# A change to a kernel

A Trainium2 kernel in raw Bass. Each change is traced through the code before it is run; then its result is given, and at the end why.

## The inputs

From the reference program:

~~~python
kernel_name = 'mk_gnn_preln_d2_gnn_r32_1899d2'
~~~

The reference program's inputs, by name, type and shape:

~~~text
x: float32 [3125, 64]
src: int32 [103125]
dst: int32 [103125]
edge_weight: float32 [103125]
L0_gnn_W0: float32 [64, 64]
L0_gnn_b0: float32 [64]
L0_gnn_W1: float32 [64, 64]
L0_gnn_b1: float32 [64]
L1_gnn_W1: float32 [128, 128]
L1_gnn_b1: float32 [128]
L1_gnn_W2: float32 [128, 64]
L1_gnn_b2: float32 [64]
~~~

## The kernel

This version passes the check below. Parts that the changes do not touch are left out, as marked.

~~~python
import math
import concourse.bass as bass
from concourse import mybir
from contextlib import ExitStack
N = 3125
F = 64
HID = 128
E = 103125
PN = 125
NB = N // PN
TE = 128
GT = 16
GE = GT * TE
NG = -(-E // GE)
PAIRS = (NG - 1) // 2
AHEAD = 2
TILES = (NG + AHEAD) * GT
LAST = -(-(E - (NG - 1) * GE) // TE)
NS = 128
# ... lines 20 to 22 left out
DB = EB // 2
TURNS, TAIL = divmod(NG, 2)
CHUNKS = [range(b, min(b + CB, NB)) for b in range(0, NB, CB)]
W = 72
HW = W // 2
HR = 3 * HW
NV = -(-N // W)
NW = N + W
# ... lines 31 to 36 stand in the diff
MAXNORM = 1.0 - 0.004
ATANH_MAXNORM = math.atanh(MAXNORM)
ARENA = 30928
ARTANH = [1.0 / k for k in (13, 11, 9, 7, 5, 3)]
SMALL = 0.3
def gnn_kernel(nc, x, src_t, dst_t, w_t, w0T, b0, w1T, b1, W1, eb1, W2, eb2, out):
    f32, bf16, i32 = mybir.dt.float32, mybir.dt.bfloat16, mybir.dt.int32
    ALU = mybir.AluOpType
    ACT = mybir.ActivationFunctionType
    X = mybir.AxisListType.X
    ctx = ExitStack()
    with ctx:
        def sb(name, shape, dt=f32):
            return ctx.enter_context(nc.sbuf_tensor(name, shape, dt))
        def sem(name):
            return ctx.enter_context(nc.semaphore(name))
        xt_d = nc.dram_tensor("xt_table", (N, F), f32, kind="Internal").ap()
        p_d = nc.dram_tensor("p_table", (N, HID), f32, kind="Internal").ap()
        qf_d = nc.dram_tensor("q_full", (N, HID), f32, kind="Internal").ap()
        slot_d = nc.dram_tensor("slot_rows", (NG + AHEAD, 2 * EB * NS), bf16, kind="Internal").ap()
        a_d = nc.dram_tensor("adjacency", (NG, 128, NB * W), f32, kind="Internal").ap()
# ... lines 58 to 61 left out
        x_sb = sb("x_sb", [PN, NB, F])
        A = sb("A", [PN, NB, F])
# ... lines 64 to 66 left out
        B = Bw[0:PN, :].rearrange("p (b f) -> p b f", b=NB)
        C = Cw[0:PN, :].rearrange("p (b f) -> p b f", b=NB)
        HT = HTw[0:F + 1, 0:NB * PN].rearrange("f (b p) -> f b p", b=NB)
        aggTw = sb("aggTw", [128, NW])
        RT = sb("RT", [HID, NW])
        degree = RT[0:1, :]
# ... lines 73 to 77 left out
        W2_sb = sb("W2_sb", [HID, F])
# ... lines 79 to 83 left out
        ident2 = sb("ident2", [128, F])
        ones = sb("ones", [128, 128])
        onesb = sb("onesb", [128, 128], bf16)
        before = sb("before", [128, 128], bf16)
# ... lines 88 to 97 left out
        basef = sb("basef", [128, NG + AHEAD])
        tabi = sb("tabi", [1, NG + AHEAD], i32)
        flag = sb("flag", [128, 6])
# ... lines 101 to 107 left out
        slot_dst = sb("slot_dst", [128, NG + AHEAD, NB], bf16)
        slot_row = [sb(f"slot_row{k}", [2 * EB, NS], bf16) for k in range(2)]
# ... lines 110 to 118 left out
        S1 = [carve(GT * NS // 2, bf16).rearrange("p (s t) -> p s t", t=GT) for _ in range(2)]
# ... lines 120 to 131 left out
        rankT = carve(TILES // 2, bf16)
        slot_of = carve(NS * GT // 2, bf16).rearrange("p (s t) -> p s t", t=GT)
# ... lines 134 to 136 left out
        PQ = carve(NB * HID)[0:PN].rearrange("p (b h) -> p b h", h=HID)
        P3 = carve(NB * 3 * HID // 2, bf16, PN).rearrange("p (b c h) -> p b c h", c=3, h=HID)
# ... lines 139 to 146 left out
        OTs = [carve(NB * NS // 2, bf16, PN).rearrange("p (b s) -> p b s", s=NS) for _ in range(2)]
        Os = [carve(NB * W).rearrange("p (b w) -> p b w", w=W) for _ in range(2)]
        end = at[0]
        OTd = [[v.bitcast(bf16).rearrange("p (b s) -> p b s", s=NS) for v in pair] for pair in (
            (A[0:HR, :, :].rearrange("p b f -> p (b f)"), aggTw[0:HR, 0:NB * NS // 2]),
            (HTw[0:HR, 0:NB * NS // 2], HTw[0:HR, NB * NS // 2:NB * NS]))]
        src_bc, dst_bc = Bw[:, :].bitcast(bf16), Cw[0:112, :].bitcast(bf16)
        at[0] = early
        Q3 = carve(NB * 3 * HID // 2, bf16, PN).rearrange("p (b c h) -> p b c h", c=3, h=HID)
        RQ = carve(NB * HID, parts=PN).rearrange("p (b h) -> p b h", h=HID)
        assert at[0] <= end - NB * HID
        at[0] = end - NB * HID
        QF = carve(NB * HID, parts=PN).rearrange("p (b h) -> p b h", h=HID)
# ... lines 160 to 166 left out
        PS = ctx.enter_context(nc.psum_tensor("PS", [128, 4096], f32))
        MU = PS[0:PN, 0:NB * F].rearrange("p (b f) -> p b f", b=NB)
        def bank(n):
            return PS[:, 512 * n:512 * n + 512]
        prefix_ps = bank(0)[:, 0:GT * EB].rearrange("p (t b) -> p t b", b=EB)
        slots_ps = bank(1)[:, 0:FIELDS * EB].rearrange("p (f b) -> p f b", b=EB)
        agg_ps = bank(2)[:, 0:W]
        row_t_ps = bank(3)[0:2 * EB, 0:NS]
        agg2_ps = [bank(4 + k)[:, 0:W] for k in range(2)]
        cnt_ps = bank(3)[0:1, 0:W]
        blocks_ps = [bank(4 + c)[:, 0:len(bs) * W].rearrange("p (b w) -> p b w", w=W)
                     for c, bs in enumerate(CHUNKS)]
        any_ps = bank(6)[:, 0:W]
# ... lines 180 to 193 stand in the diff
        agg_cleared = sem("agg_cleared")
        square_asked, square_set = sem("square_asked"), sem("square_set")
        xt_set, xt_stored = sem("xt_set"), sem("xt_stored")
        p_ps, p_set, q_ps, q_set = sem("p_ps"), sem("p_set"), sem("q_ps"), sem("q_set")
        p_first, p_rest, p_second = sem("p_first"), sem("p_rest"), sem("p_second")
        q_first, q_read, q_second = sem("q_first"), sem("q_read"), sem("q_second")
        ht_quad = sem("ht_quad")
        p_stored, q3_set, q_stored = sem("p_stored"), sem("q3_set"), sem("q_stored")
        self_ps, self_set = sem("self_ps"), sem("self_set")
        fin_ps, fin_set, out_stored = sem("fin_ps"), sem("fin_set"), sem("out_stored")
        q_tail = sem("q_tail")
        begun = sem("begun")
        loop_sems = []
        def counts(name, n=1):
            made = [sem(f"{name}{i}") for i in range(n)]
            loop_sems.extend(made)
            return made if n > 1 else made[0]
        def nth(i):
            return i + 1 + PRIMED
        primed = sem("primed")
        bucket_set, field_set, prefix_done, rank_set, slot1_set, slots_done, slots_set = (
            counts(n) for n in ("bucket_set", "field_set", "prefix_done", "rank_set", "slot1_set", "slots_done",
# ... lines 216 to 220 left out
        a_stored = sem("a_stored")
        a_in = [sem(f"a_in{k}") for k in range(SECOND)]
# ... lines 223 to 225 left out
        bc_in = sem("bc_in")
        qs_in = [sem(f"qs_in{k}") for k in range(2)]
# ... lines 228 to 230 left out
        row_stored, p3_set = sem("row_stored"), sem("p3_set")
        any_idx, any_gathered, any_gathered_q = ([sem(f"{n}{i}") for i in range(3)] for n in (
# ... lines 233 to 236 left out
        qf_stored, any_cleared = sem("qf_stored"), sem("any_cleared")
# ... lines 238 to 243 left out
        def turns(eng, body):
# ... lines 245 to 249 left out
            if TAIL:
                body(NG - 1, 0)
        def is_last(g):
            return isinstance(g, int) and g == NG - 1
        def from_third(g):
            return not (isinstance(g, int) and g < 2)
        def second_groups(eng, body):
            whole = (NG - SECOND) // SECOND - 1
            first = NG - whole * SECOND
# ... lines 259 to 264 left out
        def window(eng, group):
            return eng.value_load(tabi[0:1, bass.ds(group, 1)], min_val=0, max_val=N - 1)
        def in_order(eng, stage):
            eng.wait_ge(table_set if stage == 0 else ranks_checked, 1)
            return eng.value_load(oki[0:1, stage:stage + 1], min_val=0, max_val=1)
        @block.sync
        def _(sp):
            sp.dma_start(x_sb[:, :, :], x.rearrange("(p b) f -> p b f", b=NB)).then_inc(x_in, 16)
# ... lines 273 to 282 left out
            sp.dma_start(W2_sb[:, :], W2[:, :]).then_inc(weights_in, 16)
            sp.wait_ge(consts_set, 15)
            sp.dma_start(q_d[N:NW, :], ZQ[:, :]).then_inc(q_tail, 16)
# ... lines 286 to 294 left out
            def store_rows(g, k):
                sp.wait_ge(row_set, nth(g))
                last = slot_d[bass.ds(g, 1), :]
                sp.dma_start(last.rearrange("g (b s) -> (g b) s", s=NS), slot_row[k][:, :])\
# ... lines 299 to 304 left out
            def any_indices(i):
                with sp.Fori(0, NG) as g:
                    sp.wait_ge(any_rows[i], nth(g - 1))
                    sp.dma_start(idx[0][:, :], src_t[:, bass.ds(g * GT, GT)]).then_inc(any_idx[i], 16)
            def store_table(l):
                sp.wait_ge(xt_set, l + 1)
                sp.dma_start(xt_d.rearrange("(p b) f -> p b f", b=NB), A[:, :, :]).then_inc(xt_stored, 16)
            fast = in_order(sp, 0)
            with sp.If(fast == 1):
# ... lines 314 to 317 left out
            fast = in_order(sp, 1)
            for l in range(2):
                with sp.If(fast == 0):
                    store_table(l)
                    any_indices(l)
                if l == 1:
                    with sp.If(fast == 1):
                        second_groups(sp, load_blocks)
            def by_sixteens(dest, source):
                return [(dest[ps], source[ps]) for ps in (slice(0, 112), slice(112, PN))]
            def load_rows(g):
                row = slot_d[bass.ds(g, 1), :].rearrange("g s -> (g s)")
                sp.wait_ge(s_source_set, nth(g - 1))
                sp.dma_start(src_bc, row[0:NB * NS].partition_broadcast(128)).then_inc(bc_in, 16)
                sp.wait_ge(s_spread_set, nth(g - 1))
                sp.dma_start(dst_bc, row[EB * NS:(EB + NB) * NS].partition_broadcast(112)).then_inc(bc_in, 16)
            sp.wait_ge(norm_in, 3)
            with sp.If(fast == 1):
                load_rows(0)
            with sp.If(fast == 0):
                sp.wait_ge(p_set, len(QUADS))
                for d, s in by_sixteens(p_d.rearrange("(p b) f -> p b f", b=NB), PQ):
                    sp.dma_start(d, s).then_inc(p_stored, 16)
                sp.wait_ge(q_set, len(QUADS))
# ... lines 342 to 350 left out
            def load_window(g, k):
                if from_third(g):
                    sp.wait_ge(s_t_done, nth(len(QUADS) * (g - 1) - 1))
# ... lines 354 to 357 left out
                    load_window(g + 1, 1 - k)
            with sp.If(fast == 1):
                sp.wait_ge(q3_set, len(QUADS))
                for d, s in by_sixteens(q_d[0:N, :].rearrange("(p b) f -> p (b f)", b=NB),
                                        Q3.rearrange("p b c f -> p (b c f)")):
                    sp.dma_start(d, s).then_inc(q_stored, 16)
                sp.wait_ge(q_stored, 32)
# ... lines 365 to 373 stand in the diff
            pool.memset(ones[:, :], 1.0).then_inc(consts_set, 1)
            pool.memset(ident[:, :], 0.0).then_inc(consts_set, 1)
            pool.iota(rampi[:, :], [[1, 128]], base=0, channel_multiplier=0).then_inc(consts_set, 1)
            pool.iota(colpi[:, :], [[0, 1]], base=0, channel_multiplier=1).then_inc(consts_set, 1)
            pool.iota(vtabi[:, :], [[W, NV]], base=0, channel_multiplier=0).then_inc(consts_set, 1)
            pool.memset(onesb[:, :], 1.0).then_inc(consts_set, 1)
            pool.memset(before[:, :], 1.0).then_inc(consts_set, 1)
# ... lines 381 to 395 left out
            pool.memset(aggTw[:, :], 0.0).then_inc(agg_cleared, 1)
            def any_gather(i, table, dest):
                with pool.Fori(0, NG) as g:
# ... lines 399 to 406 left out
                        pool.wait_ge(any_qidx[i], nth(g))
                        pool.sem_inc(begun, 1)
                        for t in range(GT):
                            pool.indirect_dma_start(GP[1][:, t, :], None, qf_d[:, :],
                                                    bass.IndirectOffsetOnAxis(ap=idx[1][:, t:t + 1], axis=0))\
                                .then_inc(any_gathered_q[i], 16)
            fast = in_order(pool, 1)
# ... lines 414 to 420 stand in the diff
                with pool.If(fast == 0):
                    pool.wait_ge(xt_stored, 16 * (l + 1))
                    any_gather(l, xt_d, G)
            with pool.If(fast == 0):
                pool.wait_ge(p_stored, 32)
                pool.wait_ge(qf_stored, 16)
                any_gather(2, p_d, GP[0])
        @block.scalar
        def _(sc):
            done = {"asked": 0, "answers": 0, "squares": 0}
            def answer(fn):
                done["asked"] += 1
                done["answers"] += 1
                sc.wait_ge(asked, done["asked"])
                nc.scalar.activation(ans[0:PN, :], arg[0:PN, :], fn).then_inc(answered, 1)
            def answer_tanh():
                answer(ACT.Sqrt)
                sc.wait_ge(answered, done["answers"])
                done["answers"] += 1
                nc.scalar.activation(arg[0:PN, :], ans[0:PN, :], ACT.Tanh).then_inc(answered, 1)
            def square(dst, source):
                done["squares"] += 1
                sc.wait_ge(square_asked, done["squares"])
                nc.scalar.activation(dst, source, ACT.Square).then_inc(square_set, 1)
            def copy_ht(e):
                for c, bs in enumerate(QUADS):
                    sc.wait_ge(ht_ps, len(QUADS) * e + c + 1)
                    ps = bank(c)[0:F, 0:PN * len(bs)].rearrange("f (b p) -> f b p", p=PN)
                    nc.scalar.activation(HT[0:F, bs[0]:bs[-1] + 1, :], ps, ACT.Copy).then_inc(ht_quad, 1)
            def take_slots(g, k):
                sc.wait_ge(slots_done, nth(g))
                sc.wait_ge(onehots_set, nth(g - 2))
# ... lines 453 to 457 left out
            def third_weights(g, k):
                sc.wait_ge(slots_set, nth(g))
                sc.wait_ge(dst1_set, nth(g))
                sc.wait_ge(blocks_done[-1], nth(g - 2))
                for bs in CHUNKS[1:]:
                    for b in bs:
                        last = nc.scalar.activation(WD[k][:, 2, b, :], OD[:, b, :], ACT.Copy, scale=third[k][:, b:b + 1])
                    last.then_inc(third_set, 1)
            def take_rows(g, k):
                sc.wait_ge(row_done, nth(g))
                sc.wait_ge(row_saved, nth(g - 2))
                nc.scalar.activation(slot_row[k][:, :], row_t_ps, ACT.Copy).then_inc(row_set, 1)
            def evict(g, k, n):
# ... lines 471 to 473 left out
                sc.wait_ge(saved, nth(g - 2))
                sc.wait_ge(applied, nth(g - 2))
                for c, bs in enumerate(CHUNKS):
                    sc.wait_ge(blocks_done[c], nth(g))
                    nc.scalar.activation(AB[k][:, bs[0]:bs[-1] + 1, :], blocks_ps[c], ACT.Copy)\
                        .then_inc(blocks_set[c], 1)
            answer(ACT.Sqrt)
            sc.wait_ge(primed, 1)
            sc.wait_ge(consts_set, 15)
# ... lines 483 to 485 left out
            for l in range(2):
                sc.wait_ge(mu_ps, l + 1)
                square(B[:, :, :], MU)
                answer_tanh()
                answer(ACT.Sqrt)
                answer(ACT.Ln)
                if l == 0:
                    fast = in_order(sc, 0)
                    with sc.If(fast == 1):
                        take_slots(0, 0)
                        take_rows(0, 0)
# ... lines 497 to 509 stand in the diff
                    answer_tanh()
            answer(ACT.Sqrt)
            copy_ht(1)
            def quad(table, c):
                return table[:, QUADS[c][0]:QUADS[c][-1] + 1]
            for c in range(len(QUADS)):
                sc.wait_ge(p_ps, c + 1)
                nc.scalar.activation(quad(PQ, c), pq_ps[c], ACT.Copy).then_inc(p_set, 1)
                sc.wait_ge(p_set, c + 1)
                nc.scalar.activation(quad(P3, c)[:, :, 0, :], quad(PQ, c), ACT.Copy).then_inc(p_first, 1)
            with sc.If(fast == 0):
                for c in range(len(QUADS)):
                    sc.wait_ge(q_ps, c + 1)
                    nc.scalar.activation(quad(QF, c), pq_ps[c], ACT.Copy).then_inc(q_set, 1)
                    sc.wait_ge(q_set, c + 1)
                    sc.sem_inc(q_read, 1)
            with sc.If(fast == 1):
                for c in range(len(QUADS) + 1):
                    if c < len(QUADS):
                        sc.wait_ge(q_ps, c + 1)
                        nc.scalar.activation(quad(Q3, c)[:, :, 0, :], pq_ps[c], ACT.Copy).then_inc(q_first, 1)
                        sc.wait_ge(p_rest, c + 1)
                        nc.scalar.activation(quad(P3, c)[:, :, 1, :], quad(RP, c), ACT.Copy).then_inc(p_second, 1)
                    if c:
                        sc.wait_ge(q_read, c)
                        nc.scalar.activation(quad(Q3, c - 1)[:, :, 1, :], quad(RQ, c - 1), ACT.Copy)\
                            .then_inc(q_second, 1)
            sc.wait_ge(self_ps, 1)
            for c in range(0, NB, 4):
                n = min(4, NB - c)
                ps = PS[:, 128 * c:128 * c + 500][:, 0:PN * n].rearrange("f (b p) -> f b p", b=n)
                last = nc.scalar.activation(RT[:, 0:N].rearrange("f (p b) -> f b p", b=NB)[:, c:c + n, :],
                                            ps, ACT.Relu)
            last.then_inc(self_set, 1)
            def relu(g, k):
                sc.wait_ge(s_sum_done, nth(g - 2))
                for q, bs in enumerate(QUADS):
                    sc.wait_ge(s_t_done, nth(len(QUADS) * g + q))
                    nc.scalar.activation(Hs[k][:, bs[0]:bs[-1] + 1, :], ts_ps[(k + q) % 2][:, 0:len(bs), :], ACT.Relu)\
                        .then_inc(s_relu_set, 1)
            with sc.If(fast == 1):
                sc.wait_ge(q_stored, 32)
                sc.wait_ge(p3_set, len(QUADS))
                turns(sc, relu)
        @block.vector
        def _(ve):
# ... lines 556 to 558 left out
            def link(ins):
                n_vec[0] += 1
                ins.then_inc(vec, 1)
                ve.wait_ge(vec, n_vec[0])
# ... lines 563 to 576 left out
            P_ = slice(0, PN)
            def row(i):
                return rows[P_, i, :]
            a_, s_ = arg[P_, :], ans[P_, :]
            SS, S, NX, ATN, T, Q_, Z, T1, T2, T3, AC, BC = range(12)
            def tt(o, i, j, op):
                link(ve.tensor_tensor(o, i, j, op))
# ... lines 584 to 595 left out
            def wide(r):
                return r.unsqueeze(2).broadcast_to([PN, NB, F])
            def layer_norm(dst, source):
                link(ve.tensor_reduce(row(T1), source, X, ALU.add))
                ts(row(T1), row(T1), 1.0 / F, ALU.mult)
                tt(dst, source, wide(row(T1)), ALU.subtract)
                tt(C[:, :, :], dst, dst, ALU.mult)
                link(ve.tensor_reduce(row(T2), C[:, :, :], X, ALU.add))
                ask(ve.tensor_scalar(a_, row(T2), 1.0 / F, 1e-5, ALU.mult, ALU.add))
                link(ve.reciprocal(row(T1), s_))
                link(ve.scalar_tensor_tensor(dst, dst, 0.0, wide(row(T1)), ALU.max, ALU.mult))
            def linear(l):
                y = yb[P_, l, :].unsqueeze(1).broadcast_to([PN, NB, F])
# ... lines 609 to 611 left out
                tt(C[:, :, :], MU, y, ALU.mult)
                ask_square()
                link(ve.tensor_reduce(row(Z), C[:, :, :], X, ALU.add))
                squares_ready()
                link(ve.tensor_reduce(row(Q_), B[:, :, :], X, ALU.add))
# ... lines 617 to 620 left out
                tt(row(T3), row(T), row(Z), ALU.mult)
# ... lines 622 to 630 left out
                tt(row(T2), row(BC), row(Z), ALU.mult)
# ... lines 632 to 655 left out
                tt(A[:, :, :], MU, wide(row(AC)), ALU.mult)
                tt(C[:, :, :], y, wide(row(BC)), ALU.mult)
                ve.tensor_tensor(A[:, :, :], A[:, :, :], C[:, :, :], ALU.add).then_inc(xt_set, 1)
            ve.memset(HT[F:F + 1, :, :], 1.0).then_inc(consts_set, 1)
# ... lines 660 to 666 left out
            ve.tensor_tensor(ident2[:, :], ident[:, 0:F], ident[:, F:2 * F], ALU.add)
            ve.tensor_copy(slot_of, rampb[:, 0:NS].unsqueeze(2).broadcast_to([128, NS, GT]))
            ve.tensor_copy(colp[:, :], colpi[:, :])
            link(ve.tensor_copy(vtab[:, :], vtabi[:, :]))
            for a in range(2):
                ts(halfp[:, 2 + a:3 + a], colp[:, :], float((a + 1) * HW), ALU.is_ge, -float(HW), ALU.mult)
            tt(halfp[:, 2:3], halfp[:, 2:3], halfp[:, 3:4], ALU.add)
            tt(halfp[:, 0:1], halfp[:, 2:3], colp[:, :], ALU.add)
            ts(halfp[:, 1:2], halfp[:, 0:1], float(HW), ALU.add)
# ... lines 676 to 681 left out
            link(ve.scalar_tensor_tensor(u[0], u[1], -float(NB), u[0], ALU.mult, ALU.add))
            ts(u[2], u[0], 0.0, ALU.is_lt)
            ts(u[3], u[0], float(NB), ALU.is_ge)
            tt(u[3], u[3], u[2], ALU.subtract)
            tt(u[1], u[1], u[3], ALU.add)
            link(ve.scalar_tensor_tensor(u[0], u[3], -float(NB), u[0], ALU.mult, ALU.add))
# ... lines 688 to 691 left out
            link(ve.tensor_scalar(basef[:, :], PS[:, 3584:3584 + NG + AHEAD], 0.0, None, ALU.max))
            tt(offT[:, :].rearrange("p (g t) -> p g t", t=GT), dstT[:, :].rearrange("p (g t) -> p g t", t=GT),
               basef[:, :].unsqueeze(2).broadcast_to([128, NG + AHEAD, GT]), ALU.subtract)
# ... lines 695 to 700 left out
            ts(u[2], offT[:, :], float(W), ALU.is_lt)
            link(ve.scalar_tensor_tensor(u[3], offT[:, :], 0.0, u[2], ALU.is_ge, ALU.mult))
            ve.tensor_reduce(flag[:, 0:1], u[3], X, ALU.add).then_inc(norm_in, 1)
            ve.wait_ge(base_ps, 2)
            link(ve.tensor_scalar(flag[:, 1:2], PS[:, 3072:3073], float(E), None, ALU.is_equal))
            link(ve.tensor_copy(oki[0:1, 0:1], flag[0:1, 1:2]))
            link(ve.memset(rankT, 0.0))
            ve.tensor_copy(tabi[0:1, :], basef[0:1, :]).then_inc(table_set, 1)
            ve.wait_ge(x_in, 16)
            layer_norm(A[:, :, :], x_sb[:, :, :])
            ve.wait_ge(vec, n_vec[0])
            ve.sem_inc(norm_in, 1)
            tt(C[:, :, :], A[:, :, :], A[:, :, :], ALU.mult)
            link(ve.tensor_reduce(row(SS), C[:, :, :], X, ALU.add))
# ... lines 715 to 720 left out
            link(ve.tensor_reduce(rows[P_, Q_, 0:2], ysq[P_, :, :], X, ALU.add))
            tanh_scale(row(T), row(NX), row(Q_))
            tt(yb[P_, :, :], yb[P_, :, :], rows[P_, T, 0:2].unsqueeze(2).broadcast_to([PN, 2, F]), ALU.mult)
            tt(ysq[P_, :, :], yb[P_, :, :], yb[P_, :, :], ALU.mult)
            link(ve.tensor_reduce(y2s[P_, :], ysq[P_, :, :], X, ALU.add))
# ... lines 726 to 728 left out
            def bucket_edges(g, k):
                ve.wait_ge(prefix_done, nth(g - 2))
                ve.wait_ge(field_set, nth(g - 2))
                nc.vector.tensor_tensor(BK[k].rearrange("p t (b d) -> p t b d", d=2), pairs(rampb[:, 0:EB], GT),
                                        bktT[:, bass.ds(g * GT, GT), :].unsqueeze(2).broadcast_to([128, GT, DB, 2]),
                                        ALU.is_equal).then_inc(bucket_set, 1)
# ... lines 735 to 742 left out
            def rank_edges(g):
                ve.wait_ge(prefix_done, nth(g))
                with nc.allow_low_precision(reason="a rank below 256 is exact"):
                    nc.vector.tensor_reduce(rankT[:, bass.ds(g * GT, GT)], prefix_ps, X, ALU.max).then_inc(rank_set, 1)
            def rank_onehots(g, k):
                ve.wait_ge(slots_done, nth(g - 2))
                ve.wait_ge(rank_set, nth(g))
                nc.vector.tensor_tensor(S1[k], slot_of,
                                        rankT[:, bass.ds(g * GT, GT)].unsqueeze(1).broadcast_to([128, NS, GT]),
                                        ALU.is_equal).then_inc(slot1_set, 1)
            def slot_destinations(g, k):
                ve.wait_ge(slots_set, nth(g))
                ve.wait_ge(third_set, nth(3 * g - 1))
                nc.vector.tensor_tensor(OD.rearrange("p b (w d) -> p b w d", d=2), pairs(ramp1b[:, :], NB),
                                        slots[k][:, 1, 0:NB, :].unsqueeze(2).broadcast_to([128, NB, HW, 2]),
                                        ALU.is_equal).then_inc(dst1_set, 1)
            def slot_sources(g, k):
                ve.wait_ge(blocks_done[-1], nth(g - 2))
                nc.vector.tensor_tensor(OS[k].rearrange("p b (n d) -> p b n d", d=2), pairs(rampb[:, :], NB),
                                        slots[k][:, 0, 0:NB, :].unsqueeze(2).broadcast_to([128, NB, 64, 2]),
                                        ALU.is_equal)
# ... lines 764 to 766 left out
                    last = nc.vector.tensor_tensor(
                        WD[k][:, c, 0:n].rearrange("p b (w d) -> p b w d", d=2),
                        OD[:, 0:n].rearrange("p b (w d) -> p b w d", d=2),
                        slots[k][:, 2 + c, 0:n, :].unsqueeze(2).broadcast_to([128, n, HW, 2]), ALU.mult)
                last.then_inc(onehots_set, 1)
            def add_sums(g):
                base = window(ve, g)
                ve.wait_ge(applied, nth(g))
# ... lines 775 to 780 stand in the diff
                    bucket_edges(g + 2, k)
                    edge_fields(g + 1, 1 - k)
                    rank_onehots(g + 1, 1 - k)
                    slot_destinations(g, k)
                    slot_sources(g, k)
                    slot_weights(g, k)
                    if not (isinstance(g, int) and g < 2):
                        add_sums(g - 2)
                bucket_edges(0, 0)
                bucket_edges(1, 1)
                rank_edges(0)
                edge_fields(0, 0)
                rank_onehots(0, 0)
                for g in range(3):
                    body(g, g % 2)
# ... lines 796 to 807 stand in the diff
                    nc.vector.tensor_copy(offb[k], offT[:, bass.ds(g * GT, GT)].unsqueeze(2)
                                          .broadcast_to([128, GT, 2])).then_inc(cdloc_set, 1)
                    ve.wait_ge(cdloc_set, nth(g))
                    ve.wait_ge(counted, nth(g - 2))
                    shape = [128, GT, HW, 2]
                    nc.vector.tensor_tensor(OC[k].rearrange("p t (w d) -> p t w d", d=2),
                                            rampb[:, 0:W].rearrange("p (w d) -> p w d", d=2).unsqueeze(1)
                                            .broadcast_to(shape),
                                            offb[k].unsqueeze(2).broadcast_to(shape),
                                            ALU.is_equal).then_inc(cone_set, 1)
# ... lines 818 to 820 left out
                    win = aggTw[:, bass.ds(base, W)]
                    nc.vector.tensor_tensor(win, win, agg2_ps[k], ALU.add).then_inc(added2, 1)
                    ve.wait_ge(counted, nth(g))
                    win = degree[:, bass.ds(base, W)]
                    nc.vector.tensor_tensor(win, win, cnt_ps, ALU.add).then_inc(added2, 1)
                second_groups(ve, body)
                ve.wait_ge(added2, 2 * NG + PRIMED)
            def any_order(i):
                dest = RT if i == 2 else aggTw[0:F, :]
                source = any_ps if i == 2 else any_ps[0:F, :]
                if i < 2:
# ... lines 832 to 838 stand in the diff
                    ve.wait_ge(any_cleared, 3 * (i + 1))
                with ve.Fori(0, NG) as g:
                    cols = bass.ds(g * GT, GT)
                    if i == 2:
                        ve.wait_ge(any_rows[i], nth(g - 1))
                        nc.vector.tensor_scalar(idx[1][:, :], dstT[:, cols], 0.0, None, ALU.max)\
                            .then_inc(any_qidx[i], 1)
# ... lines 846 to 855 left out
                    with ve.Fori(0, NV) as v:
# ... lines 857 to 862 left out
                        for t in range(GT):
                            last = nc.vector.tensor_scalar(O0[:, t, :], ramp[:, 0:W], dloc[0][:, t:t + 1],
                                                           None, ALU.is_equal)
                        last.then_inc(any_onehot[i], 1)
                        ve.wait_ge(any_sum[i], nth(n))
                        ve.wait_ge(any_added[i], nth(n - 1))
                        if i < 2:
                            win = degree[:, bass.ds(v * W, W)]
                            nc.vector.tensor_tensor(win, win, any_ps[F:F + 1, :], ALU.add)
# ... lines 872 to 882 stand in the diff
                ve.sem_inc(sums_set, 1)
                ve.wait_ge(rows_ps, l + 1)
                ask_square()
                squares_ready()
                link(ve.tensor_reduce(row(Q_), B[:, :, :], X, ALU.add))
                clamp_scale(row(S), row(Q_))
                if l == 1:
                    link(ve.scalar_tensor_tensor(C[:, :, :], sums_ps[l], 0.0, B[:, :, :], ALU.is_gt, ALU.mult))
                    link(ve.tensor_reduce(row(SS), C[:, :, :], X, ALU.add))
                    tt(row(T), row(S), row(S), ALU.mult)
                    tt(row(SS), row(SS), row(T), ALU.mult)
                    tanh_scale(row(T), row(NX), row(SS))
                    tt(row(S), row(S), row(T), ALU.mult)
            for l in range(2):
                linear(l)
                if l == 0:
                    fast = in_order(ve, 0)
                    with ve.If(fast == 1):
# ... lines 901 to 907 stand in the diff
                        ve.wait_ge(xt_set, 2)
                        ve.wait_ge(agg_cleared, 3)
                        second_layer()
                with ve.If(fast == 0):
                    any_order(l)
                act_scales(l)
            link(ve.scalar_tensor_tensor(A[:, :, :], sums_ps[1], 0.0, wide(row(S)), ALU.max, ALU.mult))
            tt(x_sb[:, :, :], x_sb[:, :, :], A[:, :, :], ALU.add)
            layer_norm(A[:, :, :], x_sb[:, :, :])
            ve.sem_inc(norm_in, 1)
            ve.wait_ge(counts_ps, 1)
            link(ve.tensor_copy(row(Z), PS[0:PN, 3584:3584 + NB]))
            ts(row(Z), row(Z), 1.0, ALU.add, 1.0, ALU.max)
            link(ve.reciprocal(row(Z), row(Z)))
            tt(x_sb[:, :, :], x_sb[:, :, :], b2b[P_, :].unsqueeze(1).broadcast_to([PN, NB, F]), ALU.add)
            link(ve.memset(RT[:, N:NW], 0.0))
            def quad(table, c):
                return table[:, QUADS[c][0]:QUADS[c][-1] + 1]
            with ve.If(fast == 1):
                for c in range(len(QUADS)):
# ... lines 928 to 930 left out
                for c in range(len(QUADS) + 1):
                    if c < len(QUADS):
# ... lines 933 to 942 left out
                ve.wait_ge(p3_set, len(QUADS))
                ve.wait_ge(q3_set, len(QUADS))
            with ve.If(fast == 0):
                ve.wait_ge(self_set, 1)
            def spread_onehots(g, k):
                ve.wait_ge(bc_in, 32 * (g + 1))
                if from_third(g):
                    ve.wait_ge(s_t_done, nth(len(QUADS) * (g - 1) - 1))
                nc.vector.tensor_scalar(OTs[k].rearrange("p b s -> p (b s)"), src_bc[0:PN, :], colp[0:PN, :], None,
                                        ALU.is_equal).then_inc(s_source_set, 1)
                for a in range(2):
                    last = nc.vector.tensor_scalar(OTd[k][a].rearrange("p b s -> p (b s)"), dst_bc[0:HR, :],
                                                   halfp[0:HR, 2 + a:3 + a], None, ALU.is_equal)
                last.then_inc(s_spread_set, 1)
            def sum_onehots(g, k):
                ve.wait_ge(s_sum_done, nth(g - 2))
                nc.vector.tensor_tensor(Os[k], ramp[:, 1:1 + W].unsqueeze(1).broadcast_to([128, NB, W]),
                                        slot_dst[:, bass.ds(g, 1), :].rearrange("p g b -> p (g b)")
                                        .unsqueeze(2).broadcast_to([128, NB, W]),
                                        ALU.is_equal).then_inc(s_onehot_set, 1)
            def add_messages(g):
# ... lines 964 to 966 left out
                win = RT[:, bass.ds(base, W)]
# ... lines 968 to 974 left out
            with ve.If(fast == 1):
                spread_onehots(0, 0)
                sum_onehots(0, 0)
                ve.wait_ge(self_set, 1)
                ve.wait_ge(q_stored, 32)
                turns(ve, add_step)
                add_messages(NG - 2)
                add_messages(NG - 1)
                ve.wait_ge(rt_added, nth(NG - 1))
# ... lines 984 to 996 stand in the diff
                        last = nc.tensor.transpose(bank(c)[0:F, PN * i:PN * i + PN], A[:, b, :], ident[0:PN, 0:PN])
                    last.then_inc(ht_ps, 1)
            def product(weights, by_quad):
                for c, bs in enumerate(QUADS):
# ... lines 1001 to 1007 stand in the diff
            pe.wait_ge(vec, 1)
            mm(PS[:, 3584:3584 + NG + AHEAD], ones[0:1, :], dstT[0:1, :].rearrange("p (g t) -> p g t", t=GT)[:, :, 0],
               start=True, stop=True).then_inc(base_ps, 1)
            pe.wait_ge(norm_in, 1)
            mm(PS[:, 3072:3073], ones[:, :], flag[:, 0:1], start=True, stop=True).then_inc(base_ps, 1)
            pe.wait_ge(norm_in, 2)
            pe.wait_ge(table_set, 1)
# ... lines 1015 to 1017 left out
            def prefix(g, k):
                pe.wait_ge(bucket_set, nth(g))
                pe.wait_ge(rank_set, nth(g - 1))
                mm(prefix_ps, before[:, :], BK[k], start=True, stop=False)
                mm(prefix_ps, minus, onesb[0:1, 0:EB].unsqueeze(1).broadcast_to([1, GT, EB]), start=False, stop=False)
                for d in range(1, GT):
                    last = mm(prefix_ps[:, d:GT, :], onesb[:, :], BK[k][:, 0:GT - d, :], start=False,
                              stop=(d == GT - 1))
                last.then_inc(prefix_done, 1)
            def fill_slots(g, k):
# ... lines 1028 to 1030 left out
                for t in range(GT):
                    last = mm(slots_ps, S1[k][:, :, t], GF[k][:, t, :, :], start=(t == 0), stop=(t == GT - 1))
                last.then_inc(slots_done, 1)
            def blocks(g, k):
                pe.wait_ge(onehots_set, nth(g))
                for c, bs in enumerate(CHUNKS):
# ... lines 1037 to 1039 left out
                    for i, b in enumerate(bs):
                        for part in range(3):
                            last = mm(blocks_ps[c][:, i, :], OS[k][:, b, :], WD[k][:, part, b, :],
                                      start=(part == 0), stop=(part == 2))
                    last.then_inc(blocks_done[c], 1)
            def slot_rows(g, k):
                pe.wait_ge(slots_set, nth(g))
                pe.wait_ge(row_set, nth(g - 1))
                mm(row_t_ps, slots[k][:, 0:2, :, 0].rearrange("p f b -> p (f b)"), identb[:, :], start=True, stop=True)\
                    .then_inc(row_done, 1)
            def apply(done, sums, adjacency):
                for b in range(NB):
                    half = slice(F * (b % 2), F * (b % 2) + F)
                    last = mm(sums[half, :], A[:, b, :], adjacency[0:PN, b, :], start=(b < 2), stop=(b >= NB - 2))
                last.then_inc(done, 1)
            def first_apply(g, k):
# ... lines 1056 to 1061 stand in the diff
                if not (isinstance(g, int) and g == 0):
                    first_apply(g - 1, 1 - k)
                slot_rows(g + 1, 1 - k)
                blocks(g, k)
            def second_body(g, blocks_at, n, k):
                pe.wait_ge(a_in[blocks_at], 16 * (n + 1))
                if not (isinstance(g, int) and g < 2):
                    pe.wait_ge(added2, 2 * g - 3 + PRIMED)
# ... lines 1070 to 1072 left out
                for t in range(GT):
                    last = mm(cnt_ps, onesb[:, 0:1], OC[k][:, t, :], start=(t == 0), stop=(t == GT - 1))
                last.then_inc(counted, 1)
            def any_order(i):
                with pe.Fori(0, NG) as g:
                    with pe.Fori(0, NV) as v:
# ... lines 1079 to 1082 left out
                        for t in range(GT):
                            last = mm(any_ps if i == 2 else any_ps[0:F + 1, :],
                                      H0[:, t, :] if i == 2 else M[:, t, :], O0[:, t, :],
                                      start=(t == 0), stop=(t == GT - 1))
                        last.then_inc(any_sum[i], 1)
            for l in range(2):
                if l == 0:
                    fast = in_order(pe, 0)
                    with pe.If(fast == 1):
                        prefix(0, 0)
                        prefix(1, 1)
                        fill_slots(0, 0)
# ... lines 1095 to 1104 stand in the diff
                        pe.wait_ge(xt_set, 2)
                        second_groups(pe, second_body)
                with pe.If(fast == 0):
                    any_order(l)
# ... lines 1109 to 1123 stand in the diff
                          ones[0:1, 0:1], start=True, stop=True)
            last.then_inc(counts_ps, 1)
            pe.wait_ge(norm_in, 3)
            transposes()
            for c, bs in enumerate(QUADS):
                pe.wait_ge(ht_quad, len(QUADS) + c + 1)
                for i, b in enumerate(bs):
                    last = mm(pq_ps[c][:, i, :], HT[0:F, b, :], W1a[:, :], start=True, stop=True)
                last.then_inc(p_ps, 1)
            for c, bs in enumerate(QUADS):
                pe.wait_ge(p_set, c + 1)
                for i, b in enumerate(bs):
                    last = mm(pq_ps[c][:, i, :], HT[:, b, :], W1b[:, :], start=True, stop=True)
                last.then_inc(q_ps, 1)
            for c, bs in enumerate(QUADS):
                pe.wait_ge(q_read, c + 1)
                o = bank(c)[:, 0:PN * len(bs)]
                last = mm(o, W1ab[:, :], HT[:, bs[0]:bs[-1] + 1, :].rearrange("f b p -> f (b p)"),
# ... lines 1142 to 1144 left out
            halves = (slice(0, F), slice(F, HID))
            def spread(g, k):
                pe.wait_ge(s_spread_set, nth(g))
                pe.wait_ge(qs_in[k], 24 * (g - k) + 48)
                for q, bs in enumerate(QUADS):
                    pe.wait_ge(s_relu_set, nth(len(QUADS) * g + q - 2))
                    for e, b in enumerate(bs):
                        ps = ts_ps[(k + q) % 2][:, e, :]
                        for part in range(3):
                            mm(ps, OTs[k][:, b, :], P3[:, b, part, :], start=(part == 0), stop=False)
                        for a in range(2):
                            last = mm(ps, OTd[k][a][:, b, :], qs[k][:, a, :], start=False, stop=(a == 1))
                    last.then_inc(s_t_done, 1)
            def sum_messages(g, k):
# ... lines 1159 to 1161 left out
                for q, bs in enumerate(QUADS):
                    pe.wait_ge(s_relu_set, nth(len(QUADS) * g + q))
                    for b in bs:
                        for half in halves:
                            last = mm(rs_ps[half, :], Hs[k][:, b, half], Os[k][:, b, :], start=(b == 0),
                                      stop=(b == NB - 1))
                last.then_inc(s_sum_done, 1)
            def sum_step(g, k):
                if not is_last(g):
                    spread(g + 1, 1 - k)
                sum_messages(g, k)
            with pe.If(fast == 1):
                pe.wait_ge(p3_set, len(QUADS))
                spread(0, 0)
                turns(pe, sum_step)
# ... lines 1177 to 1186 stand in the diff
    from concourse.bass_utils import run_bass_kernel_spmd as run
    def tiles(a, fill):
        flat = np.concatenate([np.asarray(a), np.full(TILES * TE - E, fill, np.asarray(a).dtype)])
        return np.ascontiguousarray(flat.reshape(TILES, TE).T)
    given = [
        ("x", inputs["x"]), ("src", tiles(inputs["src"], 0)), ("dst", tiles(inputs["dst"], -1)),
        ("weight", tiles(inputs["edge_weight"], 0)),
        ("w0T", np.asarray(inputs["L0_gnn_W0"]).T), ("b0", inputs["L0_gnn_b0"]),
# ... lines 1195 to 1204 left out
    args.append(nc.dram_tensor("out", (N, F), mybir.dt.float32, kind="ExternalOutput").ap())
# ... lines 1206 to 1208 left out
~~~

## The check

Each version is built for the chip and then run in the instruction-level simulator with its race detector on. The run must end, and the outputs must be finite and agree with the reference within bounds. A version can fail by a data race, a semaphore race, a deadlock, NaN or inf, wrong values, a read of memory that it has not written, or a refusal by the build. The simulator fills memory that was never written with NaN and refuses most reads of bytes that still belong to an earlier tile.

## Change 1, to the kernel above

~~~diff
--- before.py
+++ after.py
@@ -31,6 +31,7 @@
 SECOND = 6
 PRIMED = 2
 QUADS = [range(b, min(b + 4, NB)) for b in range(0, NB, 4)]
+EIGHTS = [range(b, min(b + 8, NB)) for b in range(0, NB, 8)]
 OWN = 2048.0
 assert OWN >= GE
 MIN_NORM = 1e-15
@@ -180,14 +181,16 @@
         rs_ps = bank(7)[:, 0:W]
         pq_ps = [bank(c)[0:PN, :].rearrange("p (b h) -> p b h", h=HID)[:, 0:len(bs), :] for c, bs in enumerate(QUADS)]
         ts_ps = [bank(4 + i).rearrange("p (b h) -> p b h", h=HID) for i in range(2)]
-        fold_ps = [bank(c)[0:F, :] for c in range(7)]
+        fold_ps = [bank((4, 5, 6, 0, 1, 2, 3)[c])[0:F, :] for c in range(7)]
+        FOLDS = [(c, min(500, N - c)) for c in range(0, N, 500)]
+        ranks_flag_ps = bank(1)[:, 300:301]
         sums_ps = [PS[0:PN, o:o + NB * F].rearrange("p (b f) -> p b f", b=NB) for o in (2048, 2048 - F)]
         edges_in, x_in, weights_in = sem("edges_in"), sem("x_in"), sem("weights_in")
         consts_set = sem("consts_set")
         vec = sem("vec")
         asked, answered = sem("asked"), sem("answered")
         base_ps, table_set = sem("base_ps"), sem("table_set")
-        ranks_set, ranks_ps, ranks_checked = sem("ranks_set"), sem("ranks_ps"), sem("ranks_checked")
+        ranks_max, ranks_set, ranks_ps, ranks_checked = sem("ranks_max"), sem("ranks_set"), sem("ranks_ps"), sem("ranks_checked")
         norm_in, ht_ps, ht_set, mu_ps = sem("norm_in"), sem("ht_ps"), sem("ht_set"), sem("mu_ps")
         folded_ps = sem("folded_ps")
         sums_set, rows_ps, counts_ps = sem("sums_set"), sem("rows_ps"), sem("counts_ps")
@@ -365,9 +368,11 @@
                 sp.wait_ge(q_tail, 16)
                 load_window(0, 0)
                 turns(sp, load_next)
-            sp.wait_ge(fin_set, 1)
-            sp.dma_start(out.rearrange("(p b) f -> p b f", b=NB), A[:, :, :]).then_inc(out_stored, 16)
-            sp.wait_ge(out_stored, 16)
+            for n, b in ((2, slice(0, 16)), (len(EIGHTS), slice(16, NB))):
+                sp.wait_ge(fin_set, n)
+                for d, s in by_sixteens(out.rearrange("(p b) f -> p b f", b=NB)[:, b, :], A[:, b, :]):
+                    sp.dma_start(d, s).then_inc(out_stored, 16)
+            sp.wait_ge(out_stored, 64)
             sp.wait_ge(q_tail, 16)
         @block.gpsimd
         def _(pool):
@@ -414,7 +419,7 @@
             for l in range(2):
                 if l == 1:
                     with pool.If(fast == 1):
-                        pool.wait_ge(folded_ps, 1)
+                        pool.wait_ge(folded_ps, len(FOLDS))
                         pool.wait_ge(rows_ps, 1)
                         pool.memset(degree, 0.0).then_inc(agg_cleared, 1)
                         pool.memset(aggTw[:, :], 0.0).then_inc(agg_cleared, 1)
@@ -497,13 +502,11 @@
                         groups(sc, evict)
                     fast = in_order(sc, 1)
                 if l == 0:
-                    sc.wait_ge(folded_ps, 1)
-                    for c in range(0, N, 500):
-                        n = min(500, N - c)
-                        last = nc.scalar.activation(HT[0:F, :, c // NB:(c + n) // NB],
-                                                    fold_ps[c // 500][:, 0:n].rearrange("f (p b) -> f b p", b=NB),
-                                                    ACT.Relu)
-                    last.then_inc(ht_set, 1)
+                    for i, (c, n) in enumerate(FOLDS):
+                        sc.wait_ge(folded_ps, i + 1)
+                        nc.scalar.activation(HT[0:F, :, c // NB:(c + n) // NB],
+                                             fold_ps[i][:, 0:n].rearrange("f (p b) -> f b p", b=NB),
+                                             ACT.Relu).then_inc(ht_set, 1)
                 square(B[:, :, :], sums_ps[l])
                 answer(ACT.Sqrt)
                 if l == 1:
@@ -775,6 +778,10 @@
                 ve.wait_ge(added, nth(g - 1))
                 win = aggTw[:, bass.ds(base, W)]
                 nc.vector.tensor_tensor(win, win, agg_ps, ALU.add).then_inc(added, 1)
+            def ask_ranks():
+                ve.tensor_reduce(flag[:, 2:3], rankT, X, ALU.max).then_inc(ranks_max, 1)
+                ve.wait_ge(ranks_max, 1)
+                ve.tensor_scalar(flag[:, 3:4], flag[:, 2:3], float(NS - 1), None, ALU.is_le).then_inc(ranks_set, 1)
             def first_layer():
                 def body(g, k):
                     rank_edges(g + 1)
@@ -796,12 +803,13 @@
                 with ve.Fori(0, PAIRS - 1) as j:
                     body(2 * j + 3, 1)
                     body(2 * j + 4, 0)
+                ve.wait_ge(rank_set, nth(NG))
+                ask_ranks()
                 add_sums(NG - 2)
                 add_sums(NG - 1)
                 ve.wait_ge(added, nth(NG - 1))
                 ve.wait_ge(prefix_done, nth(NG - 1 + AHEAD))
                 ve.wait_ge(slots_done, nth(NG))
-                ve.wait_ge(rank_set, nth(NG))
             def second_layer():
                 def body(g, _, n, k):
                     ve.wait_ge(cone_set, nth(g - 2))
@@ -832,7 +840,7 @@
                     if i == 0:
                         ve.wait_ge(agg_cleared, 1)
                     else:
-                        ve.wait_ge(folded_ps, 1)
+                        ve.wait_ge(folded_ps, len(FOLDS))
                     ve.memset(aggTw[:, :], 0.0).then_inc(any_cleared, 1)
                     ve.memset(degree, 0.0).then_inc(any_cleared, 1)
                     ve.memset(M[:, :, F:F + 1], 1.0).then_inc(any_cleared, 1)
@@ -872,11 +880,9 @@
                         win = dest[:, bass.ds(v * W, W)]
                         nc.vector.tensor_tensor(win, win, source, ALU.add).then_inc(any_added[i], 1)
                 ve.wait_ge(any_added[i], nth(NG * NV - 1))
-            def check_ranks():
-                link(ve.tensor_reduce(flag[:, 2:3], rankT, X, ALU.max))
-                ve.tensor_scalar(flag[:, 3:4], flag[:, 2:3], float(NS - 1), None, ALU.is_le).then_inc(ranks_set, 1)
+            def answer_ranks():
                 ve.wait_ge(ranks_ps, 1)
-                link(ve.tensor_scalar(flag[:, 4:5], PS[:, 3072:3073], 128.0, None, ALU.is_equal))
+                link(ve.tensor_scalar(flag[:, 4:5], ranks_flag_ps, 128.0, None, ALU.is_equal))
                 link(ve.tensor_scalar(flag[:, 4:5], flag[:, 4:5], flag[:, 1:2], None, ALU.mult))
                 ve.tensor_copy(oki[0:1, 1:2], flag[0:1, 4:5]).then_inc(ranks_checked, 1)
             def act_scales(l):
@@ -901,7 +907,9 @@
                         ve.wait_ge(xt_set, 1)
                         ve.wait_ge(agg_cleared, 1)
                         first_layer()
-                    check_ranks()
+                    with ve.If(fast == 0):
+                        ask_ranks()
+                    answer_ranks()
                     fast = in_order(ve, 1)
                 else:
                     with ve.If(fast == 1):
@@ -984,13 +992,16 @@
             with ve.If(fast == 0):
                 any_order(2)
             ve.sem_inc(fin_ps, 1)
-            ve.wait_ge(fin_ps, 2)
-            tt(A[:, :, :], MU, wide(row(Z)), ALU.mult)
-            ve.tensor_tensor(A[:, :, :], A[:, :, :], x_sb[:, :, :], ALU.add).then_inc(fin_set, 1)
+            for c, bs in enumerate(EIGHTS):
+                b = slice(bs[0], bs[-1] + 1)
+                ve.wait_ge(fin_ps, c + 2)
+                tt(A[:, b, :], MU[:, b, :], wide(row(Z))[:, b, :], ALU.mult)
+                ve.tensor_tensor(A[:, b, :], A[:, b, :], x_sb[:, b, :], ALU.add).then_inc(fin_set, 1)
         @block.tensor
         def _(pe):
             mm = nc.tensor.matmul
             pe.wait_ge(primed, 1)
+            node_halves = (slice(0, F), slice(F, PN))
             def transposes():
                 for c, bs in enumerate(QUADS):
                     for i, b in enumerate(bs):
@@ -1001,7 +1012,8 @@
                     if by_quad:
                         pe.wait_ge(ht_quad, c + 1)
                     for b in bs:
-                        last = mm(MU[:, b, :], HT[0:F, b, :], weights, start=True, stop=True)
+                        for ps in node_halves:
+                            last = mm(MU[ps, b, :], HT[0:F, b, ps], weights, start=True, stop=True)
                 return last
             pe.wait_ge(edges_in, 48)
             pe.wait_ge(consts_set, 15)
@@ -1056,6 +1068,9 @@
                 pe.wait_ge(blocks_set[-1], nth(g))
                 pe.wait_ge(added, nth(g - 1))
                 apply(applied, agg_ps, AB[k])
+            def sum_flags():
+                pe.wait_ge(ranks_set, 1)
+                mm(ranks_flag_ps, ones[:, :], flag[:, 3:4], start=True, stop=True).then_inc(ranks_ps, 1)
             def first_body(g, k, n):
                 prefix(g + 2, k)
                 fill_slots(g + 1, 1 - k)
@@ -1095,10 +1110,11 @@
                         slot_rows(0, 0)
                         pe.wait_ge(xt_set, 1)
                         groups(pe, first_body)
+                        sum_flags()
                         first_apply(NG - 1, 0)
                         pe.wait_ge(row_set, nth(NG))
-                    pe.wait_ge(ranks_set, 1)
-                    mm(PS[:, 3072:3073], ones[:, :], flag[:, 3:4], start=True, stop=True).then_inc(ranks_ps, 1)
+                    with pe.If(fast == 0):
+                        sum_flags()
                     fast = in_order(pe, 1)
                 else:
                     with pe.If(fast == 1):
@@ -1109,15 +1125,16 @@
                 blocks = aggTw[:, 0:N].rearrange("f (p b) -> f b p", b=NB)
                 pe.wait_ge(sums_set, l + 1)
                 if l == 0:
-                    for c in range(0, N, 500):
-                        n = min(500, N - c)
-                        last = mm(fold_ps[c // 500][:, 0:n], ident2[:, :], aggTw[:, c:c + n], start=True, stop=True)
-                    last.then_inc(folded_ps, 1)
-                    pe.wait_ge(ht_set, 1)
+                    for i, (c, n) in enumerate(FOLDS):
+                        mm(fold_ps[i][:, 0:n], ident2[:, :], aggTw[:, c:c + n], start=True, stop=True)\
+                            .then_inc(folded_ps, 1)
+                    pe.wait_ge(ht_set, 3)
                 for b in range(NB):
-                    last = mm(sums_ps[l][:, b, :], blocks[:, b, :], ident2[:, :], start=True, stop=True)
+                    for ps in node_halves:
+                        last = mm(sums_ps[l][ps, b, :], blocks[:, b, ps], ident2[:, :], start=True, stop=True)
                 last.then_inc(rows_ps, 1)
                 if l == 0:
+                    pe.wait_ge(ht_set, len(FOLDS))
                     product(w1_sb[:, :], False).then_inc(mu_ps, 1)
             for b in range(NB):
                 last = mm(PS[0:PN, 3584 + b:3585 + b], degree[:, 0:N].rearrange("f (p b) -> f b p", b=NB)[:, b, :],
@@ -1177,10 +1194,12 @@
             with pe.If(fast == 0):
                 any_order(2)
             pe.wait_ge(fin_ps, 1)
-            for b in range(NB):
-                last = mm(MU[:, b, :], RT[:, 0:N].rearrange("f (p b) -> f b p", b=NB)[:, b, :], W2_sb[:, :],
-                          start=True, stop=True)
-            last.then_inc(fin_ps, 1)
+            for bs in EIGHTS:
+                for b in bs:
+                    for ps in node_halves:
+                        last = mm(MU[ps, b, :], RT[:, 0:N].rearrange("f (p b) -> f b p", b=NB)[:, b, ps], W2_sb[:, :],
+                                  start=True, stop=True)
+                last.then_inc(fin_ps, 1)
 def kernel(**inputs):
     import numpy as np
     import concourse.bacc as bacc
~~~

### Trace

**Step 1. Hunks in order.**
- `EIGHTS`: ranges 0-7, 8-15, 16-23, 24 (NB = 25).
- `fold_ps` goes to banks 4,5,6,0,1,2,3. `FOLDS` has 7 entries, the last (3000,125). `ranks_flag_ps` is bank 1, column 300. New semaphore `ranks_max`.
- sync: the output is stored in four DMAs behind `fin_set` 2 and 4; `out_stored` 64.
- gpsimd: `folded_ps` wait becomes 7.
- scalar: each fold waits `folded_ps` i+1 and increments `ht_set`.
- vector: `ask_ranks` is split off and moved ahead of the last `add_sums`; `answer_ranks` reads bank 1; the `rank_set` wait moves up; the final sum runs per eight.
- tensor: `node_halves` splits the MU and `sums_ps` matmuls; `sum_flags` moves before `first_apply(NG - 1, 0)`; folds signal singly; waits `ht_set` 3 and then 7; the final product signals per eight.

**Step 2. Fold banks.** Folds 0,1,2 occupy banks 4,5,6. `sums_ps[0]` spans columns 2048-3647, which is banks 4,5,6 and the start of 7. Can the row matmuls overwrite a fold still being read? `pe.wait_ge(ht_set, 3)` comes first, and each ACTIVATE increments only when complete, so banks 4-6 have been read. Folds 3-6 are in banks 0-3, disjoint from the rows. MU is columns 0-1599, banks 0-3, and `product(w1_sb...)` comes after `pe.wait_ge(ht_set, len(FOLDS))`, which is 7. That wait also covers all of HT. While ScalarE reads fold i, TensorE writes fold i+1 in another bank, so no collision occurs.

**Step 3. Earlier users of the fold banks.** In the ordered path TensorE has passed `blocks_set[-1]` in the last `first_apply` (banks 4-6) and `row_set` nth(51) (bank 3). VectorE's bank 0, 1 and 2 reads precede its `sums_set`, which TensorE awaits before folding. Fold 4 overwrites column 300 of bank 1, but `in_order(pe, 1)` already waits for `ranks_checked`, after `answer_ranks` read it. In the unordered path `any_ps` (bank 6) was read before `any_added`, also ahead of `sums_set`.

**Step 4. Readers of `folded_ps`.** GpSimd clears `degree` and `aggTw` after 7 folds and `rows_ps`; the fallback clear waits for 7 as well. Seven increments arrive, so neither hangs. `rows_ps` still orders the row matmuls' reads of `aggTw` before the gpsimd clear. In the fallback, layer 1 reaches that clear after VectorE's `rows_ps` wait in `act_scales(0)`.

**Step 5. Rank question, deadlock.** NG = 51. VectorE runs bodies 0,1,2 and then 24 pairs, 3 to 50. Body 50 does `rank_edges(51)`, giving 52 increments plus 2 primed = 54, and nth(51) = 54, so the moved wait is met. What does body 50 need from TensorE? It needs `prefix_done` nth(51), from body 49, and `applied` nth(48), given in TensorE body 49. TensorE body 50 needs `onehots_set` nth(50), also given in VectorE body 50. `ask_ranks` then needs no further matmul, so `sum_flags` is answered; TensorE goes on to `first_apply(50)`, and VectorE's `add_sums(49)` and `add_sums(50)` follow. There is no cycle.

**Step 6. Data of the question.** The reduce reads `rankT` after the `rank_set` wait. `flag[:, 2:3]` passes through `ranks_max`, so the same-engine read is not stale; the Trainium skill (VectorE) warns that the DRAIN alone would not make it safe. `link` is avoided here, so the static `n_vec` count does not depend on which branch runs. One branch of each pair runs, so `ranks_max`, `ranks_set` and `ranks_ps` each get one increment.

**Step 7. Bank 1 at `sum_flags`.** Could ScalarE still be reading `slots_ps` for group 51? TensorE body 50 calls `slot_rows(51, ...)`, which waits `slots_set` nth(51). The increment site in `take_slots` is left out; nothing printed places it before the last bank 1 read. The slot accumulation closed with `stop` at t = 15, and `start=True` for the flag clears bits only, so no open group loses its bits. `prefix_ps` is bank 0. VectorE reads column 300 after `ranks_ps`, and TensorE writes nothing but bank 2 before it waits for `ranks_checked`. In the fallback MU once covered bank 1, but its reads precede `xt_set` and hence, by `link` and queue order with completion waits in between, `ranks_set`: the last MU read is the linked `tt(A, MU, ...)`.

**Step 8. Half matmuls.** Outputs are partitions 0-63 and 64-124 (61 rows), start partitions 0 and 64, with matching `lhsT` columns `HT[0:F, b, ps]`. Is a 61-row output at 64 legal? The Trainium skill (TensorE) takes the column tile from the output's start partition, with 0/32/64/96 allowed, and 61 rows fit in the upper 64. Both use the same row group from partition 0, so no two row tiles write one bank. Each is a lone start/stop matmul, and the two halves clear different quadrants. `apply` already uses an output at 64 with fp32 operands. Every row 0-124 is written once, so values are unchanged.

**Step 9. First product with ScalarE copies.** Quad c's MU columns start at 256c: quad 2 reaches bank 1 behind `ht_quad` 3, and quad 6 reaches bank 3 behind 7. ScalarE is always copying a higher bank. The split does not alter this.

**Step 10. Final product.** Eight blocks × 64 columns = 512, exactly one bank. VectorE's `sem_inc` makes `fin_ps` 1; TensorE brings 2,3,4,5; VectorE waits 2,3,4,5. Reading bank 0 while TensorE writes bank 1 is clean, and the last trip handles b = 24 in bank 3. `wide(row(Z))[:, b, :]` slices [125,25,64] to match. The product in A passes through `link` before the add. A's alias as a one-hot buffer was last read by `spread` matmuls, earlier in TensorE's order than the increment to 2.

**Step 11. Stores.** `fin_set` 2 means b 0-15 are finished; 4 means b 16-24. The DMAs read A[:, 0:16] while VectorE writes other columns. `by_sixteens` is defined earlier in the same function and gives 112 and 13 partitions; four DMAs × 16 = 64, the full count awaited. The output pieces are disjoint and cover everything.

**Step 12. Weighing.** One semaphore is added; the full total cannot be formed from the printed lines. The riskiest new access is the row product over banks 4-6 while folds are still being read, closed by `pe.wait_ge(ht_set, 3)`; next is the bank 1 flag write, guarded by `slots_set` in `slot_rows`. No fault was followed to a failure, so the forecast is a pass.

Verdict before the run: it passes the check (chance of passing: 86 in 100).

### Result

The version passed the check. It also gave the right result on a Trainium2 chip.

## Why change 1 passed

A near version failed with a data race:

~~~text
PsumBankConflict: PSUM bank conflict (core 0): DVE READ(PS) and the earlier PE WRITE(PS) both use PSUM bank 0, partitions 0-31, and nothing orders them: the earlier instruction is PE instruction #18258 and engine DVE is only synchronized with PE instructions through #18251.
Prior Instruction I-6518 :  PE Matmult out=[dt.float32@PS_set+448:[[4096, 64], [1, 64]]] in=[dt.float32@W2_sb_set:[[64, 128], [1, 64]], dt.float32@RT_set+7:[[3197, 128], [25, 64]]] start_tensor_calc=True stop_tensor_calc=True tile_size=(128, 64) tile_position=(0, 0) 
[cut]
~~~

From that version to this one:

~~~diff
--- before.py
+++ after.py
@@ -32,4 +32,5 @@
 PRIMED = 2
 QUADS = [range(b, min(b + 4, NB)) for b in range(0, NB, 4)]
+EIGHTS = [range(b, min(b + 8, NB)) for b in range(0, NB, 8)]
 OWN = 2048.0
 assert OWN >= GE
@@ -368,5 +369,5 @@
                 load_window(0, 0)
                 turns(sp, load_next)
-            for n, b in ((4, slice(0, 16)), (len(QUADS), slice(16, NB))):
+            for n, b in ((2, slice(0, 16)), (len(EIGHTS), slice(16, NB))):
                 sp.wait_ge(fin_set, n)
                 for d, s in by_sixteens(out.rearrange("(p b) f -> p b f", b=NB)[:, b, :], A[:, b, :]):
@@ -992,5 +993,5 @@
                 any_order(2)
             ve.sem_inc(fin_ps, 1)
-            for c, bs in enumerate(QUADS):
+            for c, bs in enumerate(EIGHTS):
                 b = slice(bs[0], bs[-1] + 1)
                 ve.wait_ge(fin_ps, c + 2)
@@ -1194,5 +1195,5 @@
                 any_order(2)
             pe.wait_ge(fin_ps, 1)
-            for bs in QUADS:
+            for bs in EIGHTS:
                 for b in bs:
                     for ps in node_halves:
~~~

The easiest place to break is the final product, now read by VectorE while TensorE still writes. A block takes 64 fp32 columns of `MU`, so eight fill one 512-column bank. `EIGHTS` puts b 0-7, 8-15, 16-23 and 24 in banks 0, 1, 2 and 3. TensorE increments `fin_ps` after each group's last matmul, and `ve.wait_ge(fin_ps, c + 2)` therefore means that a whole bank is written and TensorE has moved to another.

The near version used `QUADS` in both loops: 256 columns, two groups per bank. Its message names a matmul writing `PS_set+448` from `RT_set+7`, which is b = 7, in the second quad and still bank 0, partitions 0-31. VectorE was synchronized only through PE #18251, and the write is PE #18258. The read is likely the first quad's `tt` on `MU`, columns 0-255; the message does not print that instruction.

The deciding rule is in the message and in the Trainium skill's PSUM page: two engines in one bank and quadrant must be ordered, even at disjoint columns. That page measured such pairs raising `PSUM_COLLISION` on trn2; the near version on a chip is not run.

The earlier overlap, row sums over banks 4-6, is closed by `pe.wait_ge(ht_set, 3)`.

The trace in hindsight. The forecast was right. Step 10 decided it: "Eight blocks × 64 columns = 512, exactly one bank", with `fin_ps` reaching 5 and VectorE waiting for 2, 3, 4, 5. The near version's message confirms that this is where the risk lay, though step 12 ranked the `ht_set` wait and the bank 1 flag write above it. The recount agrees: 54 for the moved `rank_set` wait, 7 folds, 4 × 16 = 64 for the stores. Step 7 left the `slots_set` increment in `take_slots` open as a left-out line, yet step 12 leaned on it as a guard; the simulator pass and the chip's right result agree with it but do not print it. The result also settles the legality of the 61-row output at partition 64 in step 8.

To carry over. When one engine starts to read a PSUM result piecewise while TensorE writes the rest, check that what TensorE still writes lies in another bank or quadrant than each signalled piece, or is ordered after its read; disjoint columns in the same bank and quadrant are not enough.
